# A change to a kernel

A Trainium2 kernel in raw Bass. Each change is traced through the code before it is run; then its result is given, and at the end why.

## The inputs

The reference program's inputs, by name, type and shape:

~~~text
x: float32 [4096, 128]
adj: float32 [4096, 4096]
L0_gnn_W1: float32 [128, 128]
L0_gnn_b1: float32 [128]
L0_gnn_W2: float32 [128, 128]
L0_gnn_b2: float32 [128]
L1_gnn_ff0_w: float32 [2, 128, 128]
L1_gnn_ff1_w: float32 [2, 128, 128]
L1_gnn_attn_w: float32 [2, 256]
L1_gnn_g1: float32 [128]
L1_gnn_b1: float32 [128]
L1_gnn_g2: float32 [128]
L1_gnn_b2: float32 [128]
~~~

## The kernel

This version passes the check below. Parts that the changes do not touch are left out, as marked.

~~~python
from contextlib import ExitStack
import concourse.bass as bass
from concourse import mybir
F32 = mybir.dt.float32
BF16 = mybir.dt.bfloat16
U8 = mybir.dt.uint8
I32 = mybir.dt.int32
ALU = mybir.AluOpType
ACT = mybir.ActivationFunctionType
AX_X = mybir.AxisListType.X
P = 128
GW = 512
BPG = GW // P
WIDE = 1024
JB = 2
RING = 4
SLOPE = 0.01
WINDOW = 48.0
# ... lines 19 to 22 left out
        self.turn, self.step, self.start = turn, step, start
# ... lines 24 to 29 left out
def at_turn(count):
    if isinstance(count, Count):
        assert count.start >= 0, count.start
        return count.turn * count.step + count.start
    return count
# ... lines 35 to 42 stand in the diff
    SN = 2
    G = N // WIDE
    GB = WIDE // P
# ... lines 46 to 49 left out
    s_dram = nc.dram_tensor("s_src", [K, N], F32).ap()
    ctx = ExitStack()
    with ctx:
        block_scope = ctx
        def sb(name, shape, dtype, scope=None):
            return (scope or block_scope).enter_context(nc.sbuf_tensor(name, shape, dtype))
# ... lines 56 to 67 stand in the diff
        s_const = sb("s_const", [P, K * 2], F32)
        mixed = sb("mixed", [P, K, 2 * C + 1], F32)
# ... lines 70 to 74 left out
        half = sb("half", [P, B], F32)
        ones = sb("ones", [P, P], F32)
        d_all = sb("d_all", [P, B], F32)
        d2_all = sb("d2_all", [P, B], F32)
        small = sb("small", [P, 16], F32)
        bn = sb("bn", [P, B, 6], F32)
        mv = sb("mv", [P, B, 2], F32)
        rstd = sb("rstd", [P, B], F32)
        r2 = sb("r2", [P, B], F32)
# ... lines 84 to 89 stand in the diff
        gref = sb("gref", [P, 3], F32)
        LO, TOP1, CUR = range(3)
# ... lines 92 to 111 left out
        x1 = W[:, X1, :, :]
        xT0 = W[:, Z0, :, :].rearrange("p b c -> p (b c)")
# ... lines 114 to 116 left out
        first = ExitStack()
        colbuf = sb("colbuf", [P, RING, N], F32, first)
        xw_g = sb("xw_g", [P, B, C], F32, first)
# ... lines 120 to 122 left out
        hT = sb("hT", [P, 2, GW], F32, first)
        rowpart = sb("rowpart", [P, 2], F32, first)
        colpart = sb("colpart", [P, 1], F32, first)
        colrow = sb("colrow", [P, 2, P], F32, first)
# ... lines 127 to 143 stand in the diff
        squares = sb("squares", [P, GB, C], F32)
        final = sb("final", [P, GB, C], F32)
        ps = ctx.enter_context(nc.psum_tensor("ps", [P, 8, GW], F32))
# ... lines 147 to 154 stand in the diff
        mask_loaded = [sem(f"mask_loaded{s}") for s in range(TS)]
        xw_done, xw_ready, rowsum_done, deg_step, deg_ready, root_ready = sems(
            "xw_done xw_ready rowsum_done deg_step deg_ready root_ready")
        stat_ready, pe_block, agg_done, hT_ready, hw_done, g_ready, g_copied, mask_made, tile_step = sems(
            "stat_ready pe_block agg_done hT_ready hw_done g_ready g_copied mask_made tile_step")
        own_ready, colacc_done, colrow_ready, colpart_step = sems("own_ready colacc_done colrow_ready colpart_step")
        weights_done, weights_read, gain_mix_ready, mix_step, products_ready, consts_ready = sems(
            "weights_done weights_read gain_mix_ready mix_step products_ready consts_ready")
        accT_ready, tr_done, rows_ready, stats_ready, moments_ready, scale_ready, r2_ready, pool_step = sems(
# ... lines 164 to 173 stand in the diff
            "row_in row_capped row_ready relu_made t_made chunk_done")
        ref_step, drop_ready, factor_ready, kept = sems("ref_step drop_ready factor_ready kept")
        num_copied, fold_done, fold_read, inv_ready, att_made, squared, rs_step, rs_ready = sems(
            "num_copied fold_done fold_read inv_ready att_made squared rs_step rs_ready")
        y_scaled, y_ready, exp_y_ready, elu_low, elu_ready, sum_ready = sems(
            "y_scaled y_ready exp_y_ready elu_low elu_ready sum_ready")
        fin_stats, fin_moments, fin_step, fin_scaled, fin_shifted, out_ready, stored = sems(
            "fin_stats fin_moments fin_step fin_scaled fin_shifted out_ready stored")
        act_gate, dve_gate, pool_gate, sp_gate = sems("act_gate dve_gate pool_gate sp_gate")
# ... lines 183 to 189 left out
        def bank(g):
            return ps[:, bass.ds(g, 1), :].rearrange("p o n -> p (o n)")
        def dram_block(tensor, b):
            return tensor[bass.ds(b, 1), :, :].rearrange("o p n -> (o p) n")
        def group(k):
# ... lines 195 to 212 stand in the diff
        AHEAD = 2
        LATE = AHEAD + RING
        ROUNDS = NI - 3
        FIRST_TURNS = [(u, B - RING + u) for u in range(RING)] + [(u, u) for u in range(AHEAD)]
        LAG = 2
# ... lines 218 to 226 stand in the diff
        def late(n):
            if n < AHEAD:
                return rowbuf[:, n, :], ROUNDS * RING + AHEAD + RING + n
            return colbuf[:, n - AHEAD, :], ROUNDS * RING + AHEAD + n - AHEAD
        def head_slice(tensor, h):
            return tensor[:, bass.ds(h, 1), :].rearrange("p o n -> p (o n)")
        def blocks_of(k, part=None):
# ... lines 234 to 237 left out
        def mixed_half(part, which):
            return mix[:, half_of(part), bass.ds(which, 1), :].rearrange("p b o c -> p b (o c)")
        def plane(which, blocks):
            return W[:, bass.ds(which, 1), blocks, :].rearrange("p o b c -> p (o b) c")
# ... lines 242 to 248 stand in the diff
                sp.dma_start(rowbuf[:, u % 2, lo:], adj_rows[b, :, lo:]).then_inc(row_loaded[u % 2], 16)
                sp.wait_ge(pe_block, b + 1)
# ... lines 251 to 260 stand in the diff
                sp.dma_start(colbuf[:, u, :], dram_block(adj_cols, b)).then_inc(col_loaded[u], 16)
            for u in range(RING):
                reload(u, AHEAD + u, u)
            for n in range(AHEAD):
                sp.wait_ge(pe_block, RING + n + (1 + MASK_CREDIT))
                sp.wait_ge(mask_made, RING + n + (1 + MASK_CREDIT))
                sp.dma_start(late(n)[0], dram_block(adj_cols, late(n)[1])).then_inc(row_loaded[n], 16)
# ... lines 268 to 272 left out
            def source_row(h, g):
                sp.dma_start(Rrow[:, g % 2, :], s_dram[bass.ds(h, 1), cols(g, WIDE)].rearrange("o n -> (o n)").partition_broadcast(P))\
                    .then_inc(row_in, 16)
            def store(f, k):
                sp.wait_ge(out_ready, at_turn(f + 1))
                sp.dma_start(out_v[:, blocks_of(k), :], final[:, :, :]).then_inc(stored, 16)
            def phase(q, g, next_h, f):
                for c in range(NC):
                    sp.wait_ge(t_made, at_turn(q * (G * NC) + (g * NC + c + 1)))
# ... lines 282 to 284 left out
                    if c == 6:
                        if isinstance(q, int) and g == 0:
                            sp.wait_ge(s_stored, 16)
                        else:
                            sp.wait_ge(relu_made, at_turn(q * (G * NC) + g * NC))
# ... lines 290 to 295 stand in the diff
            sp.sem_inc(stored, 16)
# ... lines 297 to 308 left out
            sp.wait_ge(stored, at_turn(last_phase * 16))
            sp.sem_inc(sp_gate, 1)
        @block.gpsimd
        def _(pool):
            pool.memset(ident[:, :], 0.0).then_inc(ident_ready, 1)
            pool.memset(half[:, :], -0.5).then_inc(ident_ready, 1)
            pool.wait_ge(ident_ready, 2)
            pool.affine_select(out=ident[:, :], in_=ident[:, :], compare_op=ALU.not_equal, fill=1.0, base=0,
                               pattern=[[-1, P]], channel_multiplier=1).then_inc(ident_ready, 1)
            pool.wait_ge(ident_ready, 3)
            pool.tensor_copy(ident_u8[:, :], ident[:, :]).then_inc(ident_ready, 1)
            pool.memset(ones[:, :], 1.0).then_inc(consts_ready, 1)
# ... lines 321 to 331 stand in the diff
                    pool.wait_ge(colpart_step, 2 * (b - LAG - 1))
                pool.partition_all_reduce(colrow[:, b % 2, :], colacc[:, cols(b)], P, bass.bass_isa.ReduceOp.add)\
                    .then_inc(colrow_ready, 1)
            pool.wait_ge(products_ready, 2)
            pool.partition_all_reduce(s_const[:, :], wab[:, :], P, bass.bass_isa.ReduceOp.add).then_inc(consts_ready, 1)
# ... lines 337 to 359 stand in the diff
                pool.sem_inc(pool_gate, 1)
                pool.tensor_scalar(rs[:, half_of(part)], sumsq[:, half_of(part)], 1.0 / C, LN_EPS, ALU.mult, ALU.add)\
                    .then_inc(rs_step, 1)
                pool.wait_ge(rs_step, at_turn(u + 1))
                pool.tensor_tensor(rs[:, half_of(part)], rs[:, half_of(part)], half[:, 0:BPG], ALU.pow).then_inc(rs_ready, 1)
            def final_scale(f):
                pool.wait_ge(fin_moments, at_turn(f + 1))
                pool.sem_inc(pool_gate, 1)
                pool.tensor_scalar(fin_scale[:, :], fin_mv[:, :, 1], LN_EPS, 1.0, ALU.add, ALU.mult).then_inc(fin_step, 1)
                pool.wait_ge(fin_step, at_turn(f + 1))
                pool.tensor_tensor(fin_scale[:, :], fin_scale[:, :], half[:, 0:GB], ALU.pow).then_inc(fin_scaled, 1)
# ... lines 371 to 383 left out
                row_scale(last_phase, part)
# ... lines 385 to 409 stand in the diff
                act.activation(row, row, ACT.Copy, accum_out=rowpart[:, b % 2:b % 2 + 1]).then_inc(rowsum_done, 1)
                act.wait_ge(deg_ready, b + 1)
                act.activation(small[:, 3:4], small[:, 1:2], ACT.Sqrt).then_inc(root_ready, 1)
# ... lines 413 to 439 left out
            def copy_sum(k):
# ... lines 441 to 443 left out
                act.activation(hT[:, k % SN, :], ps[:, k, :], ACT.Copy).then_inc(accT_ready, 1)
            def copy_turned(k):
                act.wait_ge(x1t_done, k + 1)
                act.activation(x1T[:, cols(k, GW)], ps[:, k, :], ACT.Copy).then_inc(x1T_ready, 1)
            def read_z(r):
                act.wait_ge(z_done, r + 1)
                act.activation(W[:, Z0:Z1 + 1:2, 2 * r:2 * r + 2, :],
                               ps[:, 2 + r % Z_BANKS, :].rearrange("p (b h c) -> p h b c", b=2, h=K), ACT.Copy).then_inc(z_read, 1)
            for k in range(NG):
# ... lines 453 to 459 stand in the diff
            read_z(1)
            act.wait_ge(mix_done, 1)
# ... lines 462 to 476 stand in the diff
                act.wait_ge(below_ready, at_turn(q + 1))
                act.activation(ratio[:, :], below[:, :], ACT.Exp, scale=1.0 - SLOPE)
# ... lines 479 to 491 stand in the diff
                if c == 0:
                    act.wait_ge(row_ready, at_turn(q * G + (g + 1)))
                for j in range(JB):
                    last = act.activation(T[:, c % TS, j, :], Rrow[:, g % 2, :], ACT.Relu,
                                          scale=ratio[:, c * JB + j:c * JB + j + 1], bias=small[:, 8:9])
                last.then_inc(relu_made, 1)
            def exp_factor(q, g):
                act.wait_ge(drop_ready, at_turn(q * G + (g - G + 1)))
                act.activation(factor[:, blocks_of(g)], drop[:, :], ACT.Exp).then_inc(factor_ready, 1)
# ... lines 501 to 538 left out
            def ending(s, m, h, k, finish):
# ... lines 540 to 546 left out
                    exp_y(m, h, (s - 14) // 4)
# ... lines 548 to 559 stand in the diff
                        if g >= back:
# ... lines 561 to 581 left out
        def _(v):
            v.sem_inc(rowsum_done, ROW_CREDIT)
            v.sem_inc(mask_made, MASK_CREDIT)
# ... lines 585 to 590 stand in the diff
                lo, u = (b + LAG) * P, b % RING
                if b == 0:
                    v.wait_ge(xw_done, NG)
                    v.tensor_copy(colacc[:, lo:], colbuf[:, u, lo:]).then_inc(colacc_done, 1)
                else:
                    v.wait_ge(colacc_done, b)
                    v.tensor_tensor(colacc[:, lo:], colacc[:, lo:], colbuf[:, u, lo:], ALU.add).then_inc(colacc_done, 1)
            for b in range(B):
# ... lines 599 to 626 left out
                v.tensor_tensor(small[:, 5:6], d, small[:, 1:2], ALU.mult).then_inc(deg_step, 1)
                v.wait_ge(deg_step, b * DS + 7)
                v.wait_ge(pe_block, b + 1)
                v.wait_ge(xw_ready, b // RING + 1)
                v.wait_ge(col_loaded[u], 16 * (b // RING + 1))
                own = colbuf[:, u, cols(b)]
                v.tensor_tensor(own, own, ident[:, :], ALU.add)
# ... lines 634 to 640 stand in the diff
            v.wait_ge(mix_step, 3)
            v.tensor_scalar(gain_mix[:, :], ident[:, :], vec[:, 0:1], vec[:, 4:5], ALU.mult, ALU.add).then_inc(gain_mix_ready, 1)
            for k in range(NG):
                v.wait_ge(hw_done, k + 1)
                v.tensor_tensor(xw_g[:, group(k), :], ps[:, k, :].rearrange("p (b c) -> p b c", c=C),
                                bcast(d2_all[:, group(k)], C), ALU.mult).then_inc(g_ready, 1)
            v.tensor_scalar(ff1T[:, :, :], ff1T[:, :, :], 1.0 / K, None, ALU.mult).then_inc(mix_step, 1)
# ... lines 648 to 665 left out
            def add_self(block, b):
                own = block[:, bass.ds(b * P, P)]
                v.tensor_tensor(own, own, ident[:, :], ALU.add).then_inc(own_ready, 1)
            def make_mask(turn, block, b, tile, stored):
# ... lines 670 to 672 left out
                own = mtile[:, tile, bass.ds(b * P, P)]
# ... lines 674 to 680 left out
            with v.Fori(0, ROUNDS) as i:
                for u in range(RING):
                    v.wait_ge(col_loaded[u], i * 16 + 16 * (NI + 1))
                    add_self(colbuf[:, u, :], i * RING + (AHEAD + u))
                    v.wait_ge(own_ready, i * RING + (AHEAD + u + 1))
# ... lines 686 to 698 stand in the diff
                v.wait_ge(rows_ready, k + 1)
                for b in range(k * BPG, (k + 1) * BPG):
                    last = v.bn_stats(bn[:, b, :], x1[:, b, :])
                last.then_inc(stats_ready, 1)
            def moments(k):
                v.wait_ge(stats_ready, k + 1)
                for b in range(k * BPG, (k + 1) * BPG):
# ... lines 706 to 712 stand in the diff
                                                  scalar=d_all[:, b:b + 1], in1=x1[:, b, :],
                                                  op0=ALU.mult, op1=ALU.add)
# ... lines 715 to 725 stand in the diff
            v.tensor_tensor(st[:, :, :], ps[:, 0, 0:2 * K * B].rearrange("p (b m) -> p m b", m=2 * K),
                            r2[:, :].unsqueeze(1).broadcast_to([P, 2 * K, B]), ALU.mult).then_inc(st_step, 1)
            v.wait_ge(st_step, 1)
            v.tensor_tensor(st[:, :, :], st[:, :, :], bcast(s_const[:, :], B), ALU.add).then_inc(st_ready, 1)
            v.wait_ge(st_ready, 1)
            v.tensor_reduce(span[:, 0:K], st[:, K:2 * K, :], AX_X, ALU.max).then_inc(span_step, 1)
            v.tensor_reduce(span[:, K:2 * K], st[:, K:2 * K, :], AX_X, ALU.min).then_inc(span_step, 1)
            v.wait_ge(span_step, 2)
            v.tensor_scalar(span[:, K:2 * K], span[:, K:2 * K], -1.0, None, ALU.mult).then_inc(span_ready, 1)
            def set_window(q, h):
                v.tensor_scalar(gref[:, LO:LO + 1], gref[:, CUR:CUR + 1], -WINDOW, None, ALU.add).then_inc(gref_step, 1)
                v.tensor_scalar(below[:, :], head_slice(st, 2 + h), gref[:, CUR:CUR + 1], 0.0, ALU.subtract, ALU.min)\
                    .then_inc(below_ready, 1)
            def set_inside(q, h, stage):
# ... lines 740 to 742 left out
                else:
                    v.wait_ge(inside_step, at_turn(q * 2 + 1))
                    v.wait_ge(gref_step, at_turn(q * 2 + 2))
# ... lines 746 to 752 stand in the diff
                v.wait_ge(exp_ready, at_turn(q + 1))
# ... lines 754 to 756 left out
                v.tensor_tensor(r2w[:, :], weight[:, :], r2[:, :], ALU.mult).then_inc(weigh_step, 1)
# ... lines 758 to 789 left out
            def reference(q, h, new_head, g, s):
                at = q * (G * 4) + (g * 4 + 2 * G - 4 * G)
                own = ref[:, blocks_of(g)]
# ... lines 793 to 881 left out
            def ending(s, m, h, k, first_pass, finish):
# ... lines 883 to 891 left out
                if finish:
                    if s in (20, 22):
                        final_stats(m, h, k, (s - 20) // 2)
                    if s == 23:
# ... lines 896 to 912 stand in the diff
                v.wait_ge(z_done, r + 1)
                v.tensor_copy(W[:, Z0:Z1 + 1:2, 2 * r:2 * r + 2, :],
                              ps[:, 2 + r % Z_BANKS, :].rearrange("p (b h c) -> p h b c", b=2, h=K)).then_inc(z_moved, 1)
            for g in range(G):
                if g == G - 1:
                    more = more_passes(v)
                for c in range(NC):
                    mask(0, g, c)
                    if g == 0:
# ... lines 922 to 937 stand in the diff
                        v.memset(A[:, blocks_of(G - 1), :], 0.0).then_inc(kept, 1)
# ... lines 939 to 942 left out
                    if g == G - 1:
                        if c == 9:
                            v.tensor_copy(gref[:, CUR:CUR + 1], gref[:, bass.ds(more == 0, 1)]).then_inc(gref_step, 1)
                        if c == 10:
                            v.wait_ge(gref_step, 3)
# ... lines 948 to 985 left out
        def _(pe):
            def multiply(*args, **kw):
                return pe.matmul(*args, skip_group_check=True, **kw)
# ... lines 989 to 996 left out
            def times_w2(k):
                pe.wait_ge(hT_ready, k + 1)
                for ib in range(BPG):
                    last = multiply(ps[:, k, cols(ib)], hT[:, k % SN, cols(ib)], w2[:, :], start=True, stop=True)
# ... lines 1001 to 1022 stand in the diff
            with pe.Fori(0, NI - 1) as i:
                for u in range(RING):
# ... lines 1025 to 1027 left out
                    add_bias(ps[:, bass.ds(i, 1), cols(u)].rearrange("p o n -> p (o n)"), u).then_inc(pe_block, 1)
            for u in range(RING):
                pe.wait_ge(col_loaded[u], NI * 16)
                pe.wait_ge(stat_ready, (NI - 1) * RING + (u + 1))
                if u < RING - 1:
# ... lines 1033 to 1039 stand in the diff
                    last = multiply(ps[:, k, :], stat[:, u, :], colbuf[:, u, cols(k, GW)], start=False, stop=k < NG - 1)
                    last.then_inc(agg_done if k < NG - 1 else pe_block, 1)
                if k == NG - 1:
                    multiply(ps[:, k, 0:2], zeros[:, 0:P], zeros[:, 0:2], start=False, stop=True).then_inc(agg_done, 1)
# ... lines 1044 to 1070 left out
            def late_sums(k, some):
                for n in some:
                    block, b = late(n)
                    if k == 0:
                        if n < AHEAD:
                            pe.wait_ge(row_loaded[n], NI * 32 + 32)
                        else:
                            pe.wait_ge(col_loaded[n - AHEAD], 16 * (NI + 1 + ROUNDS))
                        pe.wait_ge(own_ready, ROUNDS * RING + AHEAD + n + 1)
                    last = multiply(ps[:, k, :], xw_g[:, b, :], block[:, cols(k, GW)], start=False, stop=n == LATE - 1)
                if n == LATE - 1:
                    last.then_inc(agg_done, 1)
# ... lines 1083 to 1087 left out
            def turn_nodes(k):
                pe.wait_ge(x1_ready, k + 1)
                for ib in range(BPG):
                    last = pe.transpose(ps[:, k, cols(ib)], x1[:, k * BPG + ib, :], ident[:, :])
                last.then_inc(x1t_done, 1)
            def sources(k):
                pe.wait_ge(x1T_ready, k + 1)
                for ib in range(BPG):
                    b = k * BPG + ib
# ... lines 1097 to 1105 stand in the diff
                for i in range(2):
                    last = multiply(ps[:, 2 + r % Z_BANKS, cols(i, 2 * C)], x1T[:, cols(2 * r + i)],
                                    gff[:, :, :].rearrange("p k c -> p (k c)"), start=True, stop=True)
                last.then_inc(z_done, 1)
            for k in range(2):
                late_sums(k, range(LATE - 1))
            for k in range(2):
# ... lines 1113 to 1152 stand in the diff
            def chunk(q, g, c):
# ... lines 1154 to 1156 left out
                if c == 0:
# ... lines 1158 to 1164 stand in the diff
                                        start=c == 0 and j == 0, stop=c == NC - 1 and j == JB - 1)
# ... lines 1166 to 1191 left out
                        chunk(q, g, c)
                        ending(c, q * G + (g - 1), (turn >= more) if g >= 1 else (turn > more))
# ... lines 1194 to 1201 stand in the diff
    from concourse import bacc
# ... lines 1203 to 1219 stand in the diff
~~~

## The check

Each version is built for the chip and then run in the instruction-level simulator with its race detector on. The run must end, and the outputs must be finite and agree with the reference within bounds. A version can fail by a data race, a semaphore race, a deadlock, NaN or inf, wrong values, a read of memory that it has not written, or a refusal by the build. The simulator fills memory that was never written with NaN and refuses most reads of bytes that still belong to an earlier tile.

## Change 1, to the kernel above

~~~diff
--- before.py
+++ after.py
@@ -35,8 +35,8 @@
 def bcast(column, n):
     return column.unsqueeze(2).broadcast_to([column.shape[0], column.shape[1], n])
 def build(nc, t, out):
-    N, C = t["x"].shape
-    K = t["ff0"].shape[0]
+    N, C = t["adj"].shape[0], t["W1"].shape[0]
+    K = (t["weights"].shape[1] - C - 4) // (3 * C + 2)
     B = N // P
     NG = N // GW
     NI = B // RING
@@ -56,12 +56,15 @@
         def sem(name):
             return block_scope.enter_context(nc.semaphore(name))
         W = sb("W", [P, 4, B, C], F32)
+        weights = sb("weights", [P, t["weights"].shape[1] + 1], F32)
+        KC = K * C
+        w2 = weights[:, 0:C]
+        ff0, ff0T, ff1T = (weights[:, C + m * KC:C + (m + 1) * KC].rearrange("p (k c) -> p k c", c=C) for m in range(3))
+        attnT = weights[:, C + 3 * KC:C + 3 * KC + 2 * K].rearrange("p (k s) -> p k s", s=2)
+        vec = weights[:, C + 3 * KC + 2 * K:C + 3 * KC + 2 * K + 5]
         Z0, X1, Z1, ACC = range(4)
         ident = sb("ident", [P, P], F32)
         ident_u8 = sb("ident_u8", [P, P], U8)
-        vec = sb("vec", [P, 5], F32)
-        ff1T = sb("ff1T", [P, K, C], F32)
-        attnT = sb("attnT", [P, K, 2], F32)
         wa = sb("wa", [P, K * 2], F32)
         wag = sb("wag", [P, K * 2], F32)
         wab = sb("wab", [P, K * 2], F32)
@@ -84,6 +87,11 @@
         st = sb("st", [P, 2 * K, B], F32)
         s_rows = sb("s_rows", [K * B, P], F32)
         span = sb("span", [P, 2 * K], F32)
+        early_st = sb("early_st", [P, GB], F32)
+        early_rows = sb("early_rows", [GB, P], F32)
+        highest = sb("highest", [2 * K, 1], F32)
+        top_diag = sb("top_diag", [2 * K, 2 * K], F32)
+        Rrow = sb("Rrow", [P, 2, WIDE], F32)
         top = sb("top", [P, 2 * K], F32)
         npass_f = sb("npass_f", [P, 2], F32)
         npass = sb("npass", [P, 1], I32)
@@ -127,17 +135,13 @@
         colown = sb("colown", [P, P], F32, first)
         zeros = sb("zeros", [P, GW], BF16, first)
         w1 = sb("w1", [P, C], F32, first)
-        w2 = sb("w2", [P, C], F32, first)
         b1bc = sb("b1bc", [P, C], F32, first)
         b2bc = sb("b2bc", [P, C], F32, first)
-        ff0 = sb("ff0", [P, K, C], F32, first)
-        ff0T = sb("ff0T", [P, K, C], F32, first)
         gain_mix = sb("gain_mix", [P, P], F32, first)
         first.close()
         T = sb("T", [P, TS, JB, WIDE], F32)
         mring = sb("mring", [P, TS, JB, WIDE], U8)
         Yw = sb("Yw", [P, B, C], F32)
-        Rrow = sb("Rrow", [P, 2, WIDE], F32)
         A = sb("A", [P, B, 2 * C + 1], F32)
         numS = sb("numS", [P, WIDE], F32)
         mix = sb("mix", [P, GB, 2, C], F32)
@@ -147,8 +151,8 @@
         def sems(names):
             return [sem(name) for name in names.split()]
         x_loaded = [sem(f"x_loaded{k}") for k in range(NG)]
-        first_loaded, consts, xT_done, xT_ready, ident_ready, zeros_ready, skip_ready = sems(
-            "first_loaded consts xT_done xT_ready ident_ready zeros_ready skip_ready")
+        first_loaded, consts, biases_loaded, skip_loaded, ident_ready, zeros_ready, skip_ready = sems(
+            "first_loaded consts biases_loaded skip_loaded ident_ready zeros_ready skip_ready")
         row_loaded = sems("row_loaded0 row_loaded1")
         col_loaded = [sem(f"col_loaded{s}") for s in range(RING)]
         mask_stored = sems("mask_stored0 mask_stored1")
@@ -164,10 +168,12 @@
             "accT_ready tr_done rows_ready stats_ready moments_ready scale_ready r2_ready pool_step")
         x1_ready, x1t_done, x1T_ready, st_done, st_step, st_ready, s_turned, s_copied, s_stored = sems(
             "x1_ready x1t_done x1T_ready st_done st_step st_ready s_turned s_copied s_stored")
-        s_spread, spread_done, z_moved, first_capped = sems("s_spread spread_done z_moved first_capped")
+        z_moved, early_step, early_ready, early_turned, early_copied, early_stored = sems(
+            "z_moved early_step early_ready early_turned early_copied early_stored")
+        span_turned, top_step, top_done = sems("span_turned top_step top_done")
         mix_turned, mixT_ready, mix_done, mix_ready, z_done, z_read = sems(
             "mix_turned mixT_ready mix_done mix_ready z_done z_read")
-        span_step, span_ready, top_ready, npass_step, npass_ready = sems("span_step span_ready top_ready npass_step npass_ready")
+        span_step, span_ready, npass_step, npass_ready = sems("span_step span_ready npass_step npass_ready")
         gref_step, below_ready, inside_step, exp_ready, weigh_step, yw_ready = sems(
             "gref_step below_ready inside_step exp_ready weigh_step yw_ready")
         row_in, row_capped, row_ready, relu_made, t_made, chunk_done = sems(
@@ -195,18 +201,8 @@
             return slice(k * BPG, (k + 1) * BPG)
         def cols(k, n=P):
             return slice(k * n, (k + 1) * n)
-        FIRST = [(w1[:, :], t["W1"]), (b1bc[:, :], t["b1"].partition_broadcast(P)),
-                 (b2bc[:, :], t["b2"].partition_broadcast(P))]
-        CONSTS = [
-            (w2[:, :], t["W2"]),
-            (ff0[:, :, :], t["ff0"].rearrange("k o i -> o k i")),
-            (ff0T[:, :, :], t["ff0T"].rearrange("k i o -> i k o")),
-            (ff1T[:, :, :], t["ff1T"].rearrange("k i o -> i k o")),
-            (attnT[:, :, :], t["attnT"]),
-        ] + [(vec[:, m:m + 1], t[name].rearrange("(p o) -> p o", o=1))
-             for m, name in enumerate(("ln1_g", "ln1_b", "ln2_g", "ln2_b"))]
-        ALL_CONSTS = 16 * len(CONSTS)
-        ALL_FIRST = 16 * len(FIRST)
+        BIASES = [(b1bc[:, :], t["b1"].partition_broadcast(P)), (b2bc[:, :], t["b2"].partition_broadcast(P))]
+        ALL_BIASES = 16 * len(BIASES)
         ROW_CREDIT, COL_CREDIT = 2, RING
         STORE_CREDIT = 16
         MASK_CREDIT = B + COL_CREDIT
@@ -218,9 +214,10 @@
         ROW_FROM = [max(0, b - LAG + 1) for b in range(B)]
         MAX_PASSES = 1 << 12
         ZR = B // 2
-        Z_FIRST, Z_MOVED, Z_BANKS = 3, 4, 4
-        Z_WAITING = Z_FIRST + Z_MOVED + Z_BANKS
+        Z_FIRST, Z_MOVED, Z_BANKS = 10, 3, 4
+        Z_WAITING = Z_FIRST + Z_MOVED
         PHASE = NC
+        EARLY = 6
         def more_passes(eng):
             eng.wait_ge(npass_ready, 1)
             return eng.value_load(npass[0:1, 0:1], min_val=0, max_val=MAX_PASSES)
@@ -242,7 +239,8 @@
         block = ctx.enter_context(nc.Block())
         @block.sync
         def _(sp):
-            sp.wait_ge(x_loaded[NG // 2], 16)
+            for k in range(NG):
+                sp.dma_start(xT0[:, cols(k, GW)], t["xT"][:, cols(k, GW)]).then_inc(x_loaded[k], 16)
             for b in range(B):
                 u, lo = b % RING, ROW_FROM[b] * P
                 sp.wait_ge(rowsum_done, b + 1)
@@ -251,10 +249,13 @@
                 if b >= RING:
                     sp.wait_ge(colacc_done, b - RING + 1)
                 sp.dma_start(colbuf[:, u, :], adj_cols[b, :, :]).then_inc(col_loaded[u], 16)
+                if b == RING:
+                    sp.dma_start(weights[:, 0:t["weights"].shape[1]], t["weights"]).then_inc(consts, 16)
             sp.wait_ge(colacc_done, B - LAG)
             for u in range(AHEAD):
                 sp.wait_ge(rowsum_done, B + ROW_CREDIT)
                 sp.dma_start(rowbuf[:, u, :], dram_block(adj_cols, u)).then_inc(row_loaded[u], 16)
+            sp.dma_start(x1, t["x"]).then_inc(skip_loaded, 16)
             def reload(u, b, turn):
                 sp.wait_ge(pe_block, turn + (1 + MASK_CREDIT))
                 sp.wait_ge(mask_made, turn + (1 + MASK_CREDIT))
@@ -290,6 +291,8 @@
                         source_row(next_h, (g + 1) % G)
                     if c == NC - 1 and f is not None:
                         store(f, (g - 2) % G)
+            sp.wait_ge(early_stored, 16)
+            source_row(0, 0)
             sp.wait_ge(agg_done, 2 * NG)
             for s in range(SN):
                 sp.wait_ge(mask_stored[s], 16 * (B // SN) + STORE_CREDIT)
@@ -321,11 +324,6 @@
             pool.memset(keeps[:, 0:1], 1.0).then_inc(consts_ready, 1)
             pool.memset(keeps[:, 1:2], 0.0).then_inc(consts_ready, 1)
             pool.memset(mixed[:, :, 2 * C:2 * C + 1], 1.0 / C).then_inc(consts_ready, 1)
-            pool.wait_ge(first_loaded, ALL_FIRST)
-            for k in range(NG):
-                pool.wait_ge(xT_done, k + 1)
-                pool.tensor_tensor(x1[:, group(k), :], x1[:, group(k), :],
-                                   b2bc[:, :].unsqueeze(1).broadcast_to([P, BPG, C]), ALU.add).then_inc(skip_ready, 1)
             for b in range(LAG, B):
                 pool.wait_ge(colacc_done, b - LAG + 1)
                 if b >= LAG + 2:
@@ -337,23 +335,34 @@
             pool.partition_all_reduce(y_bias[:, :, :].rearrange("p k c -> p (k c)"),
                                       bff[:, :, :].rearrange("p k c -> p (k c)"), P, bass.bass_isa.ReduceOp.add)\
                 .then_inc(consts_ready, 1)
+            pool.wait_ge(biases_loaded, ALL_BIASES)
+            pool.wait_ge(skip_loaded, 16)
+            for k in range(NG):
+                pool.tensor_tensor(x1[:, group(k), :], x1[:, group(k), :],
+                                   b2bc[:, :].unsqueeze(1).broadcast_to([P, BPG, C]), ALU.add).then_inc(skip_ready, 1)
             done = [0]
             def pstep(instruction):
                 done[0] += 1
                 instruction.then_inc(pool_step, 1)
                 pool.wait_ge(pool_step, done[0])
-            for k in range(NG):
+            def scale_rows(k):
                 pool.wait_ge(moments_ready, k + 1)
                 pstep(pool.tensor_scalar(rstd[:, group(k)], mv[:, group(k), 1], LN_EPS, 1.0, ALU.add, ALU.mult))
                 pool.tensor_tensor(rstd[:, group(k)], rstd[:, group(k)], half[:, group(k)], ALU.pow).then_inc(scale_ready, 1)
-                pool.wait_ge(scale_ready, k + 1)
-                r = r2[:, group(k)]
-                pstep(pool.tensor_tensor(r, rstd[:, group(k)], rstd[:, group(k)], ALU.mult))
-                pstep(pool.tensor_tensor(r, r, mv[:, group(k), 1], ALU.mult))
+            def scale_again(k, n):
+                pool.wait_ge(scale_ready, k + n)
+                own = slice(k * BPG, (k + n) * BPG)
+                r = r2[:, own]
+                pstep(pool.tensor_tensor(r, rstd[:, own], rstd[:, own], ALU.mult))
+                pstep(pool.tensor_tensor(r, r, mv[:, own, 1], ALU.mult))
                 pstep(pool.tensor_scalar(r, r, LN_EPS, 1.0, ALU.add, ALU.mult))
-                pool.tensor_tensor(r, r, half[:, group(k)], ALU.pow).then_inc(r2_ready, 1)
-            pool.wait_ge(span_ready, 1)
-            pool.partition_all_reduce(top[:, :], span[:, :], P, bass.bass_isa.ReduceOp.max).then_inc(top_ready, 1)
+                pool.tensor_tensor(r, r, half[:, own], ALU.pow).then_inc(r2_ready, n)
+            for k in range(NG - 2):
+                scale_rows(k)
+                scale_again(k, 1)
+            scale_rows(NG - 2)
+            scale_rows(NG - 1)
+            scale_again(NG - 2, 2)
             def row_scale(m, part):
                 u = m * 2 + part
                 pool.wait_ge(squared, at_turn(u + 1))
@@ -385,25 +394,16 @@
             final_scale(last_phase - 2)
         @block.scalar
         def _(act):
-            for dst, src in FIRST:
-                act.dma_start(dst, src).then_inc(first_loaded, 16)
-            for k in range(NG):
-                act.dma_start(x1[:, group(k), :], t["x"].rearrange("(b p) c -> p b c", p=P)[:, group(k), :])\
-                    .then_inc(x_loaded[k], 16)
+            act.dma_start(w1[:, :], t["W1"]).then_inc(first_loaded, 16)
+            for dst, src in BIASES:
+                act.dma_start(dst, src).then_inc(biases_loaded, 16)
+            act.wait_ge(zeros_ready, 3)
+            act.activation(small[:, 10:11], small[:, 9:10], ACT.Sqrt)
             for s in range(SN):
                 act.sem_inc(mask_stored[s], STORE_CREDIT)
-            for i in range(NG + 1):
-                k = i
-                if k < NG:
-                    act.wait_ge(xT_done, k + 1)
-                    act.activation(xT0[:, cols(k, GW)], ps[:, k, :], ACT.Copy).then_inc(xT_ready, 1)
-                k = i - 1
-                if k >= 0:
-                    act.wait_ge(xw_done, k + 1)
-                    act.activation(xw_g[:, group(k), :].rearrange("p b c -> p (b c)"), ps[:, k, :], ACT.Copy)\
-                        .then_inc(xw_ready, 1)
-            for dst, src in CONSTS:
-                act.dma_start(dst, src).then_inc(consts, 16)
+            for k in range(NG):
+                act.wait_ge(xw_done, k + 1)
+                act.activation(xw_g[:, group(k), :].rearrange("p b c -> p (b c)"), ps[:, k, :], ACT.Copy).then_inc(xw_ready, 1)
             for b in range(B):
                 act.wait_ge(row_loaded[b % 2], 16 * (b // 2 + 1))
                 row = rowbuf[:, b % 2, ROW_FROM[b] * P:]
@@ -453,7 +453,11 @@
                 copy_sum(k)
                 if k >= 2:
                     copy_turned(k - 2)
-            copy_turned(NG - 2)
+                if k == EARLY:
+                    act.wait_ge(early_turned, 1)
+                    act.activation(early_rows[:, :], ps[0:GB, 0, 2 * P:3 * P], ACT.Copy).then_inc(early_copied, 1)
+                    act.wait_ge(early_copied, 1)
+                    act.dma_start(s_dram[0, 0:WIDE].rearrange("(b p) -> b p", p=P), early_rows[:, :]).then_inc(early_stored, 16)
             act.wait_ge(mix_turned, 1)
             act.activation(mixT[:, :, :].rearrange("p k c -> p (k c)"), ps[:, 1, 0:K * C], ACT.Copy).then_inc(mixT_ready, 1)
             read_z(0)
@@ -462,15 +466,16 @@
             for head in range(K):
                 at = head * C
                 act.activation(mixed[:, head, at:at + C], ps[:, 1, cols(K + head)], ACT.Copy).then_inc(mix_ready, 1)
-            read_z(2)
+            copy_turned(NG - 2)
+            for r in range(2, 7):
+                read_z(r)
             copy_turned(NG - 1)
-            act.wait_ge(st_ready, 1)
-            for b in range(GB):
-                act.activation(numS[:, cols(b)], ident[:, :], ACT.Copy, scale=st[:, 0, b:b + 1]).then_inc(s_spread, 1)
+            for r in range(7, Z_FIRST):
+                read_z(r)
             act.wait_ge(s_turned, 1)
             act.activation(s_rows[:, :], ps[0:K * B, 0, P:2 * P], ACT.Copy).then_inc(s_copied, 1)
             act.wait_ge(s_copied, 1)
-            act.dma_start(s_dram.rearrange("k (b p) -> (k b) p", p=P), s_rows[:, :]).then_inc(s_stored, 16)
+            act.dma_start(s_dram.rearrange("k (b p) -> (k b) p", p=P)[GB:K * B, :], s_rows[GB:K * B, :]).then_inc(s_stored, 16)
             def turn_weights(q):
                 if not isinstance(q, int):
                     act.wait_ge(relu_made, at_turn(q * (G * NC)))
@@ -479,13 +484,8 @@
                 act.activation(weight[:, :], below[:, :], ACT.Exp, scale=SLOPE).then_inc(exp_ready, 1)
                 act.wait_ge(exp_ready, at_turn(q + 1))
             def exp_row(ph, slot):
-                act.wait_ge(row_capped, at_turn(ph))
+                act.wait_ge(row_capped, at_turn(ph + 1))
                 act.activation(Rrow[:, slot, :], Rrow[:, slot, :], ACT.Exp, scale=1.0 - SLOPE).then_inc(row_ready, 1)
-            def exp_first_row():
-                for part in range(2):
-                    act.wait_ge(first_capped, part + 1)
-                    last = act.activation(Rrow[:, 0, cols(part, GW)], Rrow[:, 0, cols(part, GW)], ACT.Exp, scale=1.0 - SLOPE)
-                last.then_inc(row_ready, 1)
             def relus(q, g, c):
                 at = q * (G * NC) + (g * NC + c)
                 act.wait_ge(chunk_done, at_turn(at + 1))
@@ -548,12 +548,12 @@
                 if s in (25, 26) and finish:
                     final_rows(m - 2, k, ACC - 3 * h, s - 25)
             turn_weights(0)
-            exp_first_row()
+            exp_row(0, 0)
             for g in range(G):
                 for c in range(NC):
                     relus(0, g, c)
-                    if g == 0 and 1 <= c <= ZR - Z_FIRST - Z_MOVED:
-                        read_z(Z_FIRST + Z_MOVED + c - 1)
+                    if g == 0 and 1 <= c <= ZR - Z_WAITING:
+                        read_z(Z_WAITING + c - 1)
                     if c == 13:
                         exp_row(g + 1, (g + 1) % 2)
                     for back in (2, 1):
@@ -585,6 +585,7 @@
             v.sem_inc(t_made, TS)
             v.memset(zeros[:, :], 0.0).then_inc(zeros_ready, 1)
             v.memset(small[:, 8:9], -1.0).then_inc(zeros_ready, 1)
+            v.memset(small[:, 9:10], 1.0).then_inc(zeros_ready, 1)
             v.wait_ge(ident_ready, 4)
             DS = 7
             def add_columns(b):
@@ -634,7 +635,7 @@
                 v.tensor_scalar(stat[:, u, :], xw_g[:, b, :], d, None, ALU.mult)
                 v.tensor_scalar(diag[:, u, :], ident[:, :], small[:, 5:6], None, ALU.mult).then_inc(stat_ready, 1)
             v.tensor_tensor(d2_all[:, :], d_all[:, :], d_all[:, :], ALU.mult).then_inc(mix_step, 1)
-            v.wait_ge(consts, ALL_CONSTS)
+            v.wait_ge(consts, 16)
             v.tensor_tensor(vec[:, 4:5], vec[:, 1:2], vec[:, 0:1], ALU.subtract).then_inc(mix_step, 1)
             v.wait_ge(mix_step, 2)
             v.tensor_scalar(vec[:, 4:5], vec[:, 4:5], 1.0 / C, None, ALU.mult).then_inc(mix_step, 1)
@@ -686,13 +687,15 @@
                     make_mask(i * RING + (len(FIRST_TURNS) + u), colbuf[:, u, :], i * RING + (AHEAD + u), u % SN,
                               i * 32 + 16 * ((len(FIRST_TURNS) + u) // SN + 1))
             for n in range(LATE):
-                turn = B - LATE + n
                 block, b = late(n)
                 if n < AHEAD:
                     v.wait_ge(row_loaded[n], NI * 32 + 32)
                 else:
                     v.wait_ge(col_loaded[n - AHEAD], 16 * (NI + 1 + ROUNDS))
                 add_self(block, b)
+            for n in range(LATE):
+                turn = B - LATE + n
+                block, b = late(n)
                 v.wait_ge(own_ready, turn - RING + 1)
                 make_mask(turn, block, b, turn % SN, 16 * (turn // SN + 1))
             def stats(k):
@@ -706,7 +709,7 @@
                     last = v.bn_aggr(mv[:, b, :], bn[:, b, :])
                 last.then_inc(moments_ready, 1)
             v.wait_ge(skip_ready, NG)
-            for k in range(NG):
+            def add_skip(k):
                 v.wait_ge(tr_done, k + 1)
                 for b in range(k * BPG, (k + 1) * BPG):
                     last = v.scalar_tensor_tensor(out=x1[:, b, :], in0=ps[:, k, cols(b % BPG)],
@@ -715,11 +718,27 @@
                 last.then_inc(rows_ready, 1)
                 stats(k)
                 moments(k)
+            def normalise(k):
                 v.wait_ge(scale_ready, k + 1)
                 for b in range(k * BPG, (k + 1) * BPG):
                     last = v.tensor_scalar(x1[:, b, :], x1[:, b, :], mv[:, b, 0:1], rstd[:, b:b + 1],
                                            ALU.subtract, ALU.mult)
                 last.then_inc(x1_ready, 1)
+            for k in range(NG - 2):
+                add_skip(k)
+                normalise(k)
+                if k == EARLY - 2:
+                    v.wait_ge(st_done, 2)
+                    v.wait_ge(r2_ready, 2)
+                    v.wait_ge(consts_ready, 6)
+                    v.tensor_tensor(early_st[:, :], ps[:, 0, 0:2 * K * GB].rearrange("p (b m) -> p m b", m=2 * K)[:, 0, :],
+                                    r2[:, 0:GB], ALU.mult).then_inc(early_step, 1)
+                    v.wait_ge(early_step, 1)
+                    v.tensor_scalar(early_st[:, :], early_st[:, :], s_const[:, 0:1], None, ALU.add).then_inc(early_ready, 1)
+            add_skip(NG - 2)
+            add_skip(NG - 1)
+            normalise(NG - 2)
+            normalise(NG - 1)
             v.wait_ge(st_done, NG)
             v.wait_ge(r2_ready, NG)
             v.wait_ge(consts_ready, 6)
@@ -746,7 +765,7 @@
                     v.scalar_tensor_tensor(out=inside[:, :], in0=head_slice(st, 2 + h), scalar=gref[:, LO:LO + 1],
                                            in1=inside[:, :], op0=ALU.is_gt, op1=ALU.mult).then_inc(inside_step, 1)
             def cap_row(ph, slot):
-                v.wait_ge(row_in, at_turn(ph * 16))
+                v.wait_ge(row_in, at_turn(ph * 16 + 16))
                 v.tensor_scalar(Rrow[:, slot, :], Rrow[:, slot, :], gref[:, CUR:CUR + 1], WINDOW, ALU.add, ALU.min)\
                     .then_inc(row_capped, 1)
             def weigh_weights(q):
@@ -896,17 +915,19 @@
                         final_moments(m - 2)
                     if s == 24:
                         final_shift(m - 2)
-            v.wait_ge(top_ready, 1)
-            v.tensor_copy(gref[:, CUR:CUR + 1], top[:, 0:1]).then_inc(gref_step, 1)
-            v.tensor_copy(gref[:, TOP1:TOP1 + 1], top[:, 1:2])
+            v.wait_ge(span_turned, 1)
+            v.tensor_reduce(highest[:, :], ps[0:2 * K, 0, 3 * P:4 * P], AX_X, ALU.max).then_inc(top_step, 1)
+            v.wait_ge(top_step, 1)
+            v.tensor_scalar(top_diag[:, :], ident[0:2 * K, 0:2 * K], highest[:, :], None, ALU.mult).then_inc(top_step, 1)
+            v.wait_ge(top_done, 1)
+            v.tensor_copy(gref[:, CUR:CUR + 1], ps[:, 0, 2 * P:2 * P + 1]).then_inc(gref_step, 1)
             v.wait_ge(gref_step, 1)
             set_window(0, 0)
+            cap_row(0, 0)
             set_inside(0, 0, 0)
             set_inside(0, 0, 1)
-            v.wait_ge(spread_done, 1)
-            for part in range(2):
-                v.tensor_scalar(Rrow[:, 0, cols(part, GW)], ps[:, 6 + part, :], gref[:, CUR:CUR + 1], WINDOW, ALU.add, ALU.min)\
-                    .then_inc(first_capped, 1)
+            v.tensor_copy(gref[:, TOP1:TOP1 + 1], ps[:, 0, 2 * P + 1:2 * P + 2])
+            v.tensor_copy(top[:, :], ps[:, 0, 2 * P:2 * P + 2 * K]).then_inc(npass_step, 1)
             weigh_weights(0)
             weigh(0, 0)
             for r in range(Z_FIRST, Z_FIRST + Z_MOVED):
@@ -922,16 +943,17 @@
                         if c + 1 < NC:
                             weigh(0, c + 1)
                         if c == 4:
+                            v.wait_ge(npass_step, 1)
                             v.tensor_tensor(npass_f[:, :], top[:, 0:K], top[:, K:2 * K], ALU.add).then_inc(npass_step, 1)
                         if c == 5:
-                            v.wait_ge(npass_step, 1)
+                            v.wait_ge(npass_step, 2)
                             v.tensor_reduce(small[:, 6:7], npass_f[:, :], AX_X, ALU.max).then_inc(npass_step, 1)
                         if c == 6:
-                            v.wait_ge(npass_step, 2)
+                            v.wait_ge(npass_step, 3)
                             v.tensor_scalar(small[:, 7:8], small[:, 6:7], 1.0 / WINDOW, 0.1, ALU.mult, ALU.add)\
                                 .then_inc(npass_step, 1)
                         if c == 7:
-                            v.wait_ge(npass_step, 3)
+                            v.wait_ge(npass_step, 4)
                             v.tensor_copy(npass[:, :], small[:, 7:8]).then_inc(npass_ready, 1)
                     first_reference(g, c)
                     if g == 2 and c == 5:
@@ -1001,22 +1023,15 @@
                 last.then_inc(hw_done, 1)
             pe.sem_inc(pe_block, COL_CREDIT)
             pe.sem_inc(chunk_done, TS)
-            pe.wait_ge(first_loaded, ALL_FIRST)
+            pe.wait_ge(first_loaded, 16)
+            for k in range(NG):
+                pe.wait_ge(x_loaded[k], 16)
+                for b in range(k * BPG, (k + 1) * BPG):
+                    last = multiply(ps[:, k, cols(b % BPG)], xT0[:, cols(b)], w1[:, :], start=True, stop=True)
+                last.then_inc(xw_done, 1)
+            pe.wait_ge(biases_loaded, ALL_BIASES)
             pe.wait_ge(ident_ready, 4)
-            for i in range(NG + 1):
-                k = i
-                if k < NG:
-                    pe.wait_ge(x_loaded[k], 16)
-                    for b in range(k * BPG, (k + 1) * BPG):
-                        last = pe.transpose(ps[:, k, cols(b % BPG)], x1[:, b, :], ident[:, :])
-                    last.then_inc(xT_done, 1)
-                k = i - 1
-                if k >= 0:
-                    pe.wait_ge(xT_ready, k + 1)
-                    for b in range(k * BPG, (k + 1) * BPG):
-                        last = multiply(ps[:, k, cols(b % BPG)], xT0[:, cols(b)], w1[:, :], start=True, stop=True)
-                    last.then_inc(xw_done, 1)
-            pe.wait_ge(zeros_ready, 2)
+            pe.wait_ge(zeros_ready, 3)
             for k in range(NG):
                 pe.wait_ge(xw_ready, k + 1)
                 zero_banks(True, False, k)
@@ -1033,7 +1048,7 @@
                     aggregate(u, colbuf)
                     add_bias(ps[:, NG - 1, cols(u)], u).then_inc(pe_block, 1)
             add_bias(ps[:, NG - 1, cols(u)], u)
-            pe.wait_ge(consts, ALL_CONSTS)
+            pe.wait_ge(consts, 16)
             for i in range(NG + SN):
                 k = i
                 if k < NG:
@@ -1097,9 +1112,7 @@
                     last = multiply(ps[:, 0, cols(b, 2 * K)], x1T[:, cols(b)], wag[:, :], start=True, stop=True)
                 last.then_inc(st_done, 1)
             def multiply_z(r):
-                if r >= Z_WAITING:
-                    pe.wait_ge(z_read, Z_FIRST + r - Z_WAITING + 1)
-                elif r >= Z_FIRST + Z_BANKS:
+                if r >= Z_FIRST + Z_BANKS:
                     pe.wait_ge(z_moved, r - Z_FIRST - Z_BANKS + 1)
                 elif r >= Z_BANKS:
                     pe.wait_ge(z_read, r - Z_BANKS + 1)
@@ -1113,40 +1126,47 @@
                 late_sums(k, [LATE - 1])
             turn_sums(0)
             for k in range(2, NG):
-                late_sums(k, range(LATE))
+                late_sums(k, range(LATE // 2))
                 turn_sums(k - 1)
+                late_sums(k, range(LATE // 2, LATE))
                 turn_nodes(k - 2)
                 if k >= 3:
                     sources(k - 3)
+                if k == EARLY:
+                    pe.wait_ge(early_ready, 1)
+                    pe.transpose(ps[0:GB, 0, 2 * P:3 * P], early_st[:, :], ident[:, :]).then_inc(early_turned, 1)
             turn_sums(NG - 1)
-            turn_nodes(NG - 2)
-            sources(NG - 3)
             pe.wait_ge(mix_step, 9)
             for head in range(K):
                 at = (1 - head) * C
                 last = pe.transpose(ps[:, 1, cols(head)], mixed[:, head, at:at + C], ident[:, :])
             last.then_inc(mix_turned, 1)
-            sources(NG - 2)
             multiply_z(0)
             multiply_z(1)
+            sources(NG - 3)
             pe.wait_ge(mixT_ready, 1)
             for head in range(K):
                 last = multiply(ps[:, 1, cols(K + head)], mixT[:, head, :], gff[:, head, :], start=True, stop=True)
             last.then_inc(mix_done, 1)
+            turn_nodes(NG - 2)
+            multiply_z(2)
+            sources(NG - 2)
+            for r in range(3, 7):
+                multiply_z(r)
             turn_nodes(NG - 1)
-            multiply_z(2)
+            multiply_z(7)
             sources(NG - 1)
-            multiply_z(3)
+            multiply_z(8)
             pe.wait_ge(st_ready, 1)
             pe.transpose(ps[0:K * B, 0, P:2 * P], st[:, 0:K, :].rearrange("p k b -> p (k b)"), ident[:, :]).then_inc(s_turned, 1)
-            multiply_z(4)
-            multiply_z(5)
-            for b in range(GB):
-                pe.wait_ge(s_spread, b + 1)
-                last = multiply(ps[:, 6 + b // BPG, cols(b % BPG)], ones[:, :], numS[:, cols(b)], start=True, stop=True)
-            last.then_inc(spread_done, 1)
-            multiply_z(6)
-            for r in range(Z_FIRST + Z_BANKS, Z_WAITING):
+            multiply_z(9)
+            pe.wait_ge(span_ready, 1)
+            pe.transpose(ps[0:2 * K, 0, 3 * P:4 * P], span[:, :], ident[:, :]).then_inc(span_turned, 1)
+            multiply_z(10)
+            pe.wait_ge(top_step, 2)
+            pe.wait_ge(early_copied, 1)
+            multiply(ps[:, 0, 2 * P:2 * P + 2 * K], ones[0:2 * K, :], top_diag[:, :], start=True, stop=True).then_inc(top_done, 1)
+            for r in range(11, Z_WAITING):
                 multiply_z(r)
             pe.wait_ge(s_copied, 1)
             pe.wait_ge(mix_ready, K)
@@ -1158,7 +1178,8 @@
                     if not isinstance(q, int) or g >= 2:
                         pe.wait_ge(num_copied, at_turn(q * G + (g - 1)))
                     elif g == 1:
-                        pe.wait_ge(z_read, Z_FIRST + ZR - Z_FIRST - Z_MOVED)
+                        pe.wait_ge(z_read, ZR - Z_MOVED)
+                        pe.wait_ge(z_moved, Z_MOVED)
                 for j in range(JB):
                     for part in range(2):
                         last = multiply(ps[:, (g % 2) * 2 + part, :], Yw[:, c * JB + j, :], T[:, c % TS, j, cols(part, GW)],
@@ -1194,8 +1215,7 @@
             last_phase = Count(more, 2 * G, 2 * G - 1)
             for s in range(PHASE):
                 ending(s, last_phase, 1)
-_INS = ["x", "adj", "adjT", "W1", "b1", "W2", "b2", "ff0", "ff0T", "ff1T", "attnT",
-        "ln1_g", "ln1_b", "ln2_g", "ln2_b"]
+_INS = ["x", "xT", "adj", "adjT", "W1", "b1", "b2", "weights"]
 def kernel(x, adj, L0_gnn_W1, L0_gnn_b1, L0_gnn_W2, L0_gnn_b2, L1_gnn_ff0_w, L1_gnn_ff1_w, L1_gnn_attn_w,
            L1_gnn_g1, L1_gnn_b1, L1_gnn_g2, L1_gnn_b2):
     import numpy as np
@@ -1203,17 +1223,18 @@
     from concourse.bass_utils import run_bass_kernel_spmd
     ff0, ff1, attn = np.asarray(L1_gnn_ff0_w), np.asarray(L1_gnn_ff1_w), np.asarray(L1_gnn_attn_w)
     heads, c = ff0.shape[0], ff0.shape[1]
+    x = np.asarray(x)
+    parts = [np.asarray(L0_gnn_W2), ff0.transpose(1, 0, 2), ff0.transpose(2, 0, 1), ff1.transpose(2, 0, 1),
+             attn.reshape(heads, 2, c).transpose(2, 0, 1), *(np.asarray(v) for v in (L1_gnn_g1, L1_gnn_b1, L1_gnn_g2, L1_gnn_b2))]
     given = {
-        "x": x, "adj": adj, "adjT": np.asarray(adj).T,
-        "W1": L0_gnn_W1, "b1": L0_gnn_b1, "W2": L0_gnn_W2, "b2": L0_gnn_b2,
-        "ff0": ff0, "ff0T": ff0.transpose(0, 2, 1), "ff1T": ff1.transpose(0, 2, 1),
-        "attnT": attn.reshape(heads, 2, c).transpose(2, 0, 1),
-        "ln1_g": L1_gnn_g1, "ln1_b": L1_gnn_b1, "ln2_g": L1_gnn_g2, "ln2_b": L1_gnn_b2,
+        "x": x.reshape(-1, P, c).transpose(1, 0, 2), "xT": x.T, "adj": adj, "adjT": np.asarray(adj).T,
+        "W1": L0_gnn_W1, "b1": L0_gnn_b1, "b2": L0_gnn_b2,
+        "weights": np.concatenate([part.reshape(c, -1) for part in parts], axis=1),
     }
     arrays = {name: np.ascontiguousarray(given[name]) for name in _INS}
     nc = bacc.Bacc("TRN2", target_bir_lowering=False, num_devices=1)
     t = {name: nc.dram_tensor(f"in_{name}", arrays[name].shape, F32, kind="ExternalInput").ap() for name in _INS}
-    out = nc.dram_tensor("out", arrays["x"].shape, F32, kind="ExternalOutput").ap()
+    out = nc.dram_tensor("out", x.shape, F32, kind="ExternalOutput").ap()
     build(nc, t, out)
     r = run_bass_kernel_spmd(nc, [{f"in_{name}": a for name, a in arrays.items()}], core_ids=[0])
     return r.results[0]["out"]
~~~

### Trace

1. Hunks in order.
- `N`, `C`, `K` come from `adj`, `W1`, `weights`.
- One tile `weights` with views `w2`, `ff0`, `ff0T`, `ff1T`, `attnT`, `vec`.
- New `early_st`, `early_rows`, `highest`, `top_diag`; `Rrow` leaves the reused scope.
- `w2`, `ff0`, `ff0T` leave `first`.
- New semaphores `biases_loaded`, `skip_loaded`, `early_*`, `span_turned`, `top_step`, `top_done`.
- `BIASES` replaces `FIRST`/`CONSTS`; `Z_FIRST, Z_MOVED` = 10, 3; `Z_WAITING` = 13; `EARLY` = 6.
- SP loads `xT0`, `weights`, `x1`, and runs `source_row(0, 0)` early.
- Pool: bias add moves later; `scale_rows`/`scale_again`; the max all-reduce goes.
- ACT: loads, a dummy Sqrt, early copy from bank 0, new `read_z` order, partial `s_dram` store, `exp_row` count +1.
- DVE: third memset, split late loop, `early_st` from bank 0, `cap_row` +16, `top` from bank 0, `npass_step` +1.
- PE: no x transposes, new `multiply_z` waits, three new writes into bank 0, `z_moved` wait.
- Host: packed inputs.

2. Sizes. `ps[:, k, :]` limits NG to 8, `k == EARLY` needs NG ≥ 7, and `G = N // WIDE` makes NG even: NG = 8, N = 4096, B = 32, GB = 8, ZR = 16. With C = 128, K = 2 the packed width is 128 + 768 + 4 + 4 = 904, and (904 − 132) // 386 = 2. `vec` is columns 900:905 of a 905-wide tile; the DMA fills 0:904 and DVE writes `vec[:, 4:5]` before reading it. The part order matches the views. `Rrow` adds 8 KiB beside `first`; several tiles are left out, so the total cannot be formed.

3. Loads. PE waits `first_loaded` 16 and `x_loaded[k]` 16 before each xW group, then `biases_loaded` 32. Pool waits `biases_loaded` and `skip_loaded` before adding `b2bc` to `x1`; DVE keeps `wait_ge(skip_ready, NG)`. `consts` has one DMA, and DVE and PE wait 16. The dummy Sqrt reads `small[:, 9:10]` after `zeros_ready` 3. The removed transpose block takes `xT_done`, `xT_ready` and pool's `first_loaded` wait with it; the remaining printed pool lines read no tile that wait covered except `b2bc`.

4. Pool scales. k = 0..5 give `scale_ready` and `r2_ready` 1..6. `scale_again(6, 2)` waits `scale_ready` 8 and adds 2, so `r2_ready` = 8 = NG. DVE order `add_skip(6)`, `add_skip(7)`, `normalise(6)` needs `tr_done` 8, which `turn_sums(7)` gives before `turn_nodes(6)`. No cycle forms. The increment of 2 on a compute instruction is new and is a small build risk.

5. Early row, data order. At DVE k = 4 the read of `ps[:, 0, 0:32]` waits `st_done` 2 (PE k = 4, `sources(1)`), `r2_ready` 2, `consts_ready` 6 (four memsets, two all-reduces). PE at k = 6 waits `early_ready`; ACT waits `early_turned`, then `early_copied`; SP waits `early_stored`. The later store covers rows 8:64, disjoint from `s_dram[0, 0:1024]`. Every true dependency has its wait.

6. Early row, bank 0. Does PE write bank 0 while DVE reads it? PE k = 5 runs `turn_nodes(3)` (`x1_ready` 4), then `sources(2)` into columns 32:48, waiting only `x1T_ready` 3. PE k = 6 runs `turn_nodes(4)` (`x1_ready` 5, given by `normalise(4)`), then `sources(3)` into columns 48:64. `pe.wait_ge(early_ready, 1)` stands after `sources(k - 3)`. The DVE read follows `normalise(4)` directly and waits for `st_done` 2 only. So `sources(2)` and `sources(3)` have no order either way against the `early_st` read, on all 128 partitions. The Trainium skill, PSUM — Partial Sum Buffer, states that two engines on one bank and quadrant collide even at disjoint columns, and that guards go by bank, not by address. This is an unordered PE write and DVE read of bank 0. `normalise(4)` releases both the read and the PE path to `sources(3)`, so they also lie close in time.

7. More of bank 0. ACT copies `ps[0:8, 0, 256:384]` after `early_turned`; PE k = 7 writes `sources(4)` into columns 64:80 after `x1T_ready` 5, which ACT gives in `copy_turned(4)` before that copy. The pair is unordered in quadrant 0. Later ACT reads `ps[0:64, 0, 128:256]` after `s_turned`, while PE writes columns 384:512 after `span_ready`, DVE reduces them after `span_turned`, and PE writes 256:260 after `top_step` 2 and `early_copied`. `pe.wait_ge(s_copied, 1)` comes only after `multiply_z(12)`. Three further pairs share the bank unguarded. Before the change the printed bank 0 users formed one chain: `st_done`, `st_ready`, `s_turned`, `s_copied`.

8. Z banks, 2 + r % 4. z0, z1 take banks 2, 3 after `sources(4)` saw `x1T_ready` 5; z2 takes bank 4; z3 takes bank 5 after `x1T_ready` 7. r = 4 waits `z_read` 1, r = 10 waits 7, r = 13 waits 10 (the read of r = 9, also bank 3). r = 14, 15 wait `z_moved` 1, 2 (r = 10, 11). ACT reads 0..9 and 13..15, 13 in all, equal to `ZR - Z_MOVED`. `sources(7)` needs `copy_turned(7)`, which follows `read_z(6)`; z6 is issued before `turn_nodes(7)`, so it proceeds. The calls for r ≥ 13 and the waits inside `weigh` are left out.

9. `top`. The transpose of `span` gives [4, 128]; the maximum along the free axis, placed on a 4×4 diagonal and multiplied by `ones[0:4, :]`, puts the four maxima on every partition, as the all-reduce did. One PSUM input per DVE instruction, fp32 throughout. `npass_step` runs 1 (copy of `top`), 2, 3, 4, matching the shifted waits.

10. Row counts. `source_row(0, 0)` brings `row_in` to 16; `cap_row(0, 0)` waits 16, `exp_row(0, 0)` waits `row_capped` 1, `relus` waits `row_ready` 1. The second `source_row`, at c = 6, follows `t_made` 7, which includes a credit of TS; with TS below 7 it needs a mask that DVE issues after `cap_row(0, 0)`. TS is left out.

11. Late loops. All six `add_self` precede the masks; the last mask, turn 31, waits `own_ready` 28 = 20 + 2 + 5 + 1, the count PE uses. `late_sums(k, range(3))` ends at n = 2 and adds nothing to `agg_done`; the second half adds one.

12. Weighing. Counts, data dependencies and values hold on the printed lines, and no deadlock appears. The fault found is bank 0, now guarded by address only. The pair of step 6 lacks an order on every schedule and is met first; those of step 7 follow. A detector that compared only bytes would let the version through, and space is an open lesser risk. The forecast is a data race as a PSUM bank conflict between the `early_st` read and the `sources` matmuls.

Verdict before the run: it fails with a data race (chance of passing: 36 in 100).

### Result

The version failed with a data race.

~~~text
PsumBankConflict: PSUM bank conflict (core 0): DVE READ(ps) and the earlier PE WRITE(ps) both use PSUM bank 0, partitions 0-31, and nothing orders them: the earlier instruction is PE instruction #665 and engine DVE is only synchronized with PE instructions through #654.
Prior Instruction I-6815 :  PE Matmult out=[dt.float32@ps_set+44:[[4096, 128], [1, 4]]] in=[dt.float32@wag_set:[[4, 128], [1, 4]], dt.float32@W_set+13696:[[16384, 128], [1, 128]]] start_tensor_calc=True stop_tensor_calc=True tile_size=(128, 128) tile_position=(0, 0)  update:S[st_done]++1
Current Instruction I-4207 : DVE TensorTensor wait:S[consts_ready]>=6 out=[dt.float32@early_st_set:[[8, 128], [1, 8]]] in=[dt.float32@ps_set:[[4096, 128], [4, 8]], dt.float32@r2_set:[[32, 128], [1, 8]]] op=AluOpType.mult  update:S[early_step]++1
~~~

## Trying a fix

Step 6 found it: output column 44 is block 11, so PE #665 ends `sources(2)`; its `st_done` increment is the third, while DVE's `early_st` read counts two. Order is needed on both sides of that read, and for step 7's ACT reads against `sources(4)` and the `span` transpose.

~~~diff
--- before.py
+++ after.py
@@ -729,5 +729,5 @@
                 normalise(k)
                 if k == EARLY - 2:
-                    v.wait_ge(st_done, 2)
+                    v.wait_ge(st_done, EARLY - 3)
                     v.wait_ge(r2_ready, 2)
                     v.wait_ge(consts_ready, 6)
@@ -1131,8 +1131,11 @@
                 late_sums(k, range(LATE // 2, LATE))
                 turn_nodes(k - 2)
+                if k == EARLY:
+                    pe.wait_ge(early_ready, 1)
+                if k == EARLY + 1:
+                    pe.wait_ge(early_copied, 1)
                 if k >= 3:
                     sources(k - 3)
                 if k == EARLY:
-                    pe.wait_ge(early_ready, 1)
                     pe.transpose(ps[0:GB, 0, 2 * P:3 * P], early_st[:, :], ident[:, :]).then_inc(early_turned, 1)
             turn_sums(NG - 1)
@@ -1161,4 +1164,5 @@
             pe.transpose(ps[0:K * B, 0, P:2 * P], st[:, 0:K, :].rearrange("p k b -> p (k b)"), ident[:, :]).then_inc(s_turned, 1)
             multiply_z(9)
+            pe.wait_ge(s_copied, 1)
             pe.wait_ge(span_ready, 1)
             pe.transpose(ps[0:2 * K, 0, 3 * P:4 * P], span[:, :], ident[:, :]).then_inc(span_turned, 1)
~~~

DVE now waits for `sources(2)`, and `sources(3)` waits for `early_ready`; `sources(4)` and the `span` transpose wait for the ACT copies. No cycle appears: `sources(2)` needs only `x1T_ready` 3, `early_copied` needs work PE issues at k = 6, and `s_copied` needs `z_done` 10, which `multiply_z(9)` supplies before the new wait. No tile grows. The remaining risk is a second fault hidden behind the first, in left-out lines or reused space. Chance of passing: 73 in 100.

The patched version passed the check.

The run confirms the waits together; no run tested the `early_copied` and `s_copied` hunks alone, and the patched version was not run on a chip. The patch cures the fault and gives up overlap: PE holds `sources(3)` for `early_ready`. "`sources(2)` needs only `x1T_ready` 3" is false: ahead of it, `turn_nodes(3)` waits `x1_ready` 4, from `normalise(3)`. DVE issues `normalise(3)` before the new `st_done` wait, so that wait closes no cycle.

## Why change 1 failed

The rule comes from the Trainium skill, PSUM — Partial Sum Buffer: engines are kept apart per bank and quadrant, not per column. In the earlier kernel `v.wait_ge(st_done, NG)` put the DVE read behind every `sources` call, and PE's next use of the bank waited for `st_ready`.

On a chip, an overlap in time raises `PSUM_COLLISION` and can give the reader wrong data (not run).

The trace in hindsight. Step 6 decided it. Its words "waits for `st_done` 2 only" are false: the read also waits `r2_ready` 2 and `consts_ready` 6, and `add_skip(4)` has passed `tr_done` 5. None of these reaches `sources(2)`, so the finding stands.

The message settles step 12's doubt: the detector compares bank and partitions, not bytes alone. The build accepted the space (step 2) and the increment of 2 (step 4). The message names none of step 7's pairs; the patched version orders them with `early_copied` and `s_copied`. Step 7's count of three is short: the DVE reads of columns 256:260 after `top_done` were also unordered with ACT's read into `s_rows`, and the `s_copied` wait orders them too. Steps 8 and 10 rested on left-out lines (the later `multiply_z` calls, `weigh`, TS); the patched version leaves those lines alone and passes in the simulator.

To carry over. When a change reads part of a PSUM bank early, or parks a small result in spare columns of a bank in use, list every other engine's access to that bank and quadrant and find a semaphore that puts each one before or after the new access. A wait on the producer of the columns read does not hold back the later matmuls into the same bank.
